# A change to a kernel

A Trainium2 kernel in raw Bass. Each change is traced through the code before it is run; then its result is given, and at the end why.

## The inputs

From the reference program:

~~~python
kernel_name = 'mk_conv_seq_d4_conv_nchw256_r4_bf6723'
~~~

The reference program's inputs, by name, type and shape:

~~~text
x: float32 [16, 64, 32, 32]
L0_conv_w_qkv: float32 [768, 64]
L0_conv_w_proj: float32 [64, 256]
L0_conv_b_proj: float32 [64]
L0_conv_g1: float32 [64]
L0_conv_beta1: float32 [64]
L0_conv_g2: float32 [64]
L0_conv_beta2: float32 [64]
L0_conv_w1: float32 [256, 64]
L0_conv_b1: float32 [256]
L0_conv_w2: float32 [64, 256]
L0_conv_b2: float32 [64]
L1_conv_w1: float32 [64, 64, 3, 3]
L1_conv_g1: float32 [64]
L1_conv_b1: float32 [64]
L1_conv_m1: float32 [64]
L1_conv_v1: float32 [64]
L1_conv_w2: float32 [64, 64, 3, 3]
L1_conv_g2: float32 [64]
L1_conv_b2: float32 [64]
L1_conv_m2: float32 [64]
L1_conv_v2: float32 [64]
L2_conv_weight: float32 [1, 64, 1, 1]
L2_conv_bias: float32 [1, 64, 1, 1]
L3_conv_ln_w: float32 [64]
L3_conv_ln_b: float32 [64]
L3_conv_W_in: float32 [256, 64]
L3_conv_conv_w: float32 [128, 4]
L3_conv_conv_b: float32 [128]
L3_conv_W_x: float32 [36, 128]
L3_conv_W_dt: float32 [128, 4]
L3_conv_b_dt: float32 [128]
L3_conv_A_log: float32 [128, 16]
L3_conv_Dp: float32 [128]
L3_conv_W_out: float32 [64, 128]
~~~

## The kernel

This version passes the check below. Parts that the changes do not touch are left out, as marked.

~~~python
from contextlib import ExitStack
import concourse.bass as bass
from concourse import mybir
ALU = mybir.AluOpType
ACT = mybir.ActivationFunctionType
F32 = mybir.dt.float32
BF16 = mybir.dt.bfloat16
AX_X = mybir.AxisListType.X
P = 128
NB, C, IMG = 16, 64, 32
S = IMG * IMG
HALF = S // 2
PAIRS = NB // 2
EPS = 1e-5
DMA = 16
HEADS, DH = 8, 32
INNER = HEADS * DH
GH = P // DH
GROUPS = HEADS // GH
SCALE = float(DH) ** -0.5
KB = S // P
FLIGHT = 4
def for_both_images(vector):
    return vector.rearrange("(a c o) -> a c o", a=1, o=1).broadcast_to([2, C, 1])
def layer_norm_phase(nc, sem, x_d, gain, shift, mean_m, out_d):
    with ExitStack() as ctx:
        sb = lambda name, shape, dt=F32: ctx.enter_context(nc.sbuf_tensor(name, shape, dt))
# ... lines 28 to 35 left out
        stats = [ctx.enter_context(nc.psum_tensor(f"ln_stats{u}", [P, S], F32)) for u in range(FLIGHT)]
# ... lines 37 to 44 left out
        ROUNDS = PAIRS // FLIGHT
        @block.sync
        def _(sp):
            def load(i, u):
                sp.wait_ge(xc_done, FLIGHT * i + u + 1)
                sp.dma_start(x[:, u, :], xv[bass.ds(FLIGHT * i + u, 1)].rearrange("a p s -> (a p) s")).then_inc(x_in[u // 2], DMA)
            sp.dma_start(mm[:], mean_m).then_inc(consts_in, DMA)
            for u in range(FLIGHT):
                load(0, u)
            for n, v in enumerate((gain, shift)):
                sp.dma_start(gb[:, n:n + 1], for_both_images(v)).then_inc(consts_in, DMA)
            with sp.Fori(1, ROUNDS) as i:
                for u in range(FLIGHT):
                    load(i, u)
# ... lines 59 to 107 left out
        def _(pool):
            pool.sem_inc(xn_free, FLIGHT)
            with pool.Fori(0, ROUNDS) as i:
                for u in range(FLIGHT):
                    pool.wait_ge(xn_done, FLIGHT * i + u + 1)
                    pool.dma_start(ov[bass.ds(FLIGHT * i + u, 1)].rearrange("a p s -> (a p) s"), xn[:, u, :])\
                        .then_inc(stored[u // 2], DMA)
                    if u % 2:
                        pool.wait_ge(stored[u // 2], 2 * (i + 1) * DMA)
                        pool.sem_inc(xn_free, 2)
def attention_phase(nc, sem, xn_d, wqkvT, ident_bf, attn_d):
    NG = NB * GROUPS
    STEPS = 2 * KB
    LATE = 3
    SUMMED = 4
    SLOTS = 3
    extra = {0: [("q", 0), ("k", 0)], 1: [("q", 1), ("k", 1), ("den", 1)], 4: [("turn", 1)], 6: [("v", 0), ("v", 1)],
             9: [("den", 0)], 12: [("turn", 0)]}
    MADE_AHEAD = ("q", "k", "v")
    def max_quad(s):
        return (0, STEPS - LATE + s) if s < LATE else (1, s - LATE)
    def executed(stage, kind, which, s):
        ahead = kind in MADE_AHEAD or (kind == "turn" and which == 0) or (kind == "max" and s >= LATE)
        if stage == "lead":
            return ahead
        if stage == "last":
            return not ahead
        return not (stage == "first" and kind == "den" and which == 1)
    def period_units(stage):
        found, at = [], 0
        for s in range(STEPS):
            plan = [("max", h) for h in (0, 1)] + extra.get(s, []) + [("max", h) for h in (2, 3)]
            for kind, which in plan:
                if executed(stage, kind, which, s):
                    found.append((s, kind, which, at % SLOTS))
                at += 1
        return found
    UNITS = {stage: period_units(stage) for stage in ("lead", "first", "mid", "last")}
    N_MAX = {stage: sum(u[1] == "max" for u in us) for stage, us in UNITS.items()}
    N_EXTRA = {stage: len(us) - N_MAX[stage] for stage, us in UNITS.items()}
    def stage_before(stage, grp):
        if stage == "first":
            return "lead"
        return "first" if isinstance(grp, int) and grp == 1 else "mid"
    def counted_before(n, grp):
        if isinstance(grp, int) and grp <= 0:
            return n["lead"] * (grp + 1)
        return n["lead"] + n["first"] + n["mid"] * (grp - 1)
    def unit_count(stage, grp, unit):
        is_max = unit[1] == "max"
        same = [u for u in UNITS[stage] if (u[1] == "max") == is_max]
        return counted_before(N_MAX if is_max else N_EXTRA, grp) + same.index(unit) + 1
    def unit_of(stage, kind, which, s=None):
        return next(u for u in UNITS[stage] if u[1:3] == (kind, which) and s in (None, u[0]))
    def same_bank_before(stage, grp, unit):
        at = UNITS[stage].index(unit)
        for u in reversed(UNITS[stage][:at]):
            if u[3] == unit[3]:
                return stage, grp, u
        if stage == "lead":
            return None
        was = stage_before(stage, grp)
        return was, grp - 1, [u for u in UNITS[was] if u[3] == unit[3]][-1]
    with ExitStack() as ctx:
        sb = lambda name, shape, dt=F32: ctx.enter_context(nc.sbuf_tensor(name, shape, dt))
        ps = lambda name, shape: ctx.enter_context(nc.psum_tensor(name, shape, F32))
        xn = sb("at_xn", [P, S])
        w = sb("at_w", [P, 3 * INNER])
        ident = sb("at_ident", [P, P], BF16)
        ones = sb("at_ones", [P, P])
        ones_bf = sb("at_ones_bf", [P, P], BF16)
        QT = sb("at_QT", [P, 2, S])
        KT = sb("at_KT", [P, 2, S])
        QH = sb("at_QH", [P, 2, S], BF16)
        KH = sb("at_KH", [P, 2, S], BF16)
        V = sb("at_V", [P, 2, KB, P])
        probs = sb("at_probs", [P, KB, GH, HALF])
        prob_sums = sb("at_prob_sums", [P, 2, GH, HALF])
        pmax = sb("at_pmax", [P, 2, KB, GH])
        negm = sb("at_negm", [P, KB, GH, DH], BF16)
        nrow = sb("at_nrow", [P, 2, HALF], BF16)
        lden = sb("at_lden", [P, HALF])
        rden = sb("at_rden", [P, HALF])
        att = sb("at_att", [P, 2, HALF])
        sc = ps("at_sc", [P, GH, HALF])
        ring = ps("at_ring", [P, SLOTS, HALF])
        O = ps("at_O", [P, HALF])
        names = ("consts_in", "consts_set", "xn_in", "max_ready", "max_done", "extra_ready", "extra_done", "cast_done",
                 "negm_done", "sc_ready", "exp_done", "pv_done", "pool_sums", "lden_done", "rden_done", "od_free")
        (consts_in, consts_set, xn_in, max_ready, max_done, extra_ready, extra_done, cast_done, negm_done, sc_ready,
         exp_done, pv_done, pool_sums, lden_done, rden_done, od_free) = (sem(f"at_{n}") for n in names)
        att_stored = [sem(f"at_att_stored{n}") for n in range(2)]
        block = ctx.enter_context(nc.Block())
        def hs(h):
            return slice(h * HALF, (h + 1) * HALF)
        def blk(k):
            return slice(k * P, (k + 1) * P)
        def head(h):
            return slice(h * DH, (h + 1) * DH)
        def first_groups(grp):
            return isinstance(grp, int) and grp <= 0
        def image_loop(eng, period):
            period(0, 0, "first")
            period(1, 1, "mid")
            with eng.Fori(1, NB - 1) as i:
                for g in range(GROUPS):
                    period(GROUPS * i + g, g, "mid")
            period(NG - 2, 0, "mid")
            period(NG - 1, 1, "last")
        @block.sync
        def _(sp):
            for rows in (slice(0, C), slice(C, P)):
                sp.dma_start(w[rows, :], wqkvT).then_inc(consts_in, DMA)
            sp.dma_start(ident[:], ident_bf).then_inc(consts_in, DMA)
            def load_x(b):
                for rows in (slice(0, C), slice(C, P)):
                    sp.dma_start(xn[rows, :], xn_d[bass.ds(b, 1)].rearrange("a c s -> (a c) s")).then_inc(xn_in, DMA)
            def store(b, g, half):
                sp.wait_ge(od_free, 2 * (GROUPS * b + g) + half + 1)
                sp.dma_start(attn_d[bass.ds(b, 1), g * P:(g + 1) * P, hs(half)].rearrange("a c s -> (a c) s"),
                             att[:, half, :]).then_inc(att_stored[half], DMA)
            def image(b, stage):
                if stage != "first":
                    store(b - 1, 1, 1)
                if stage != "last":
                    at = "first" if stage == "first" else "mid"
                    sp.wait_ge(extra_ready, unit_count(at, GROUPS * b, unit_of(at, "v", 1)))
                    load_x(b + 1)
                store(b, 0, 0)
                store(b, 0, 1)
                store(b, 1, 0)
            load_x(0)
            image(0, "first")
            with sp.Fori(1, NB - 1) as i:
                image(i, "mid")
            image(NB - 1, "last")
            store(NB - 1, 1, 1)
            for half in range(2):
                sp.wait_ge(att_stored[half], NG * DMA)
        @block.tensor
        def _(pe):
            pe.wait_ge(consts_in, 3 * DMA)
            pe.wait_ge(consts_set, 3)
            def wait_for_bank(stage, grp, unit):
                before = same_bank_before(stage, grp, unit)
                if before:
                    pe.wait_ge(max_done if before[2][1] == "max" else extra_done, unit_count(*before))
            def maxima(stage, grp, par, s, heads):
                later, quad = max_quad(s)
                if not executed(stage, "max", heads[0], s):
                    return
                p = par if later == 0 else 1 - par
                if quad == 0 and heads[0] == 0:
                    pe.wait_ge(cast_done, 2 * (grp + later) + 2)
                for h in heads:
                    unit = unit_of(stage, "max", h, s)
                    wait_for_bank(stage, grp, unit)
                    nc.tensor.matmul(ring[:, unit[3], :], QH[head(h), p, blk(quad // 2)], KH[head(h), p, hs(quad % 2)],
                                     start=True, stop=True).then_inc(max_ready, 1)
            def project(stage, grp, par, half):
                if not executed(stage, "q", half, 0):
                    return
                if half == 0 and par == 1:
                    pe.wait_ge(xn_in, (grp + 3) * DMA)
                units = [unit_of(stage, kind, half) for kind in "qk"]
                for n, unit in enumerate(units):
                    wait_for_bank(stage, grp, unit)
                    rows = slice(n * C, (n + 1) * C)
                    at = n * INNER + (1 - par) * P
                    nc.tensor.matmul(ring[:, unit[3], :], w[rows, at:at + P], xn[rows, hs(half)],
                                     start=True, stop=True).then_inc(extra_ready, 1)
            def values_projected(stage, grp, par):
                if not executed(stage, "v", 0, 6):
                    return
                units = [unit_of(stage, "v", n) for n in range(2)]
                for unit in units:
                    wait_for_bank(stage, grp, unit)
                at = 2 * INNER + (1 - par) * P
                for k in range(KB):
                    n = k % 2
                    rows = slice(n * C, (n + 1) * C)
                    m = nc.tensor.matmul(ring[:, units[n][3], blk(k // 2)], xn[rows, blk(k)], w[rows, at:at + P],
                                         start=True, stop=True)
                    if k >= KB - 2:
                        m.then_inc(extra_ready, 1)
            def turn(stage, grp, half):
                if not executed(stage, "turn", half, 0):
                    return
                unit = unit_of(stage, "turn", half)
                wait_for_bank(stage, grp, unit)
                pe.wait_ge(negm_done, 2 * (grp + 1 - half) + half + 1)
                for k in range(KB // 2):
                    m = nc.tensor.matmul(ring[:, unit[3], blk(k)], negm[:, half * KB // 2 + k, :, :].rearrange("p h d -> p (h d)"),
                                         ident[:], start=True, stop=True)
                m.then_inc(extra_ready, 1)
            def denominators(stage, grp, half):
                if not executed(stage, "den", half, 0):
                    return
                unit = unit_of(stage, "den", half)
                wait_for_bank(stage, grp, unit)
                pe.wait_ge(pool_sums, SUMMED * (2 * (grp - half) + half + 1))
                srcs = [probs[:, k, :, :] for k in range(SUMMED + 1, KB)] + [prob_sums[:, half, :, :]]
                for n, src in enumerate(srcs):
                    for h in range(GH):
                        m = nc.tensor.matmul(ring[head(h), unit[3], :], ones[:, head(h)], src[:, h, :],
                                             start=(n == 0), stop=(n == len(srcs) - 1))
                m.then_inc(extra_ready, 1)
            def scores(stage, grp, par, s):
                half, kb = divmod(s, KB)
                if kb == 0:
                    at = stage if half else stage_before(stage, grp)
                    pe.wait_ge(extra_done, unit_count(at, grp if half else grp - 1, unit_of(at, "turn", half)))
                for h in range(GH):
                    if h % 2 == 0 and not (stage == "first" and s == 0):
                        pe.wait_ge(exp_done, 2 * (STEPS * grp + s - 1) + h // 2 + 1)
                    nc.tensor.matmul(sc[:, h, :], KT[head(h), par, blk(kb)], QT[head(h), par, hs(half)], start=True, stop=False)
                for h in range(GH):
                    row = slice(h * DH, h * DH + 1)
                    m = nc.tensor.matmul(sc[:, h, :], ones_bf[row, :], nrow[row, half, :], start=False, stop=True)
                    if h % 2:
                        m.then_inc(sc_ready, 1)
            def values(grp, par, s):
                half, kb = divmod(s, KB)
                if kb == 0 and not (isinstance(grp, int) and grp == 0 and half == 0):
                    pe.wait_ge(od_free, 2 * grp + half)
                for h in range(GH):
                    m = nc.tensor.matmul(O[head(h), :], V[:, par, kb, head(h)], probs[:, kb, h, :],
                                         start=(kb == 0), stop=(kb == KB - 1))
                m.then_inc(pv_done, 1)
            def period(grp, par, stage):
                for s in range(STEPS):
                    if stage != "lead":
                        scores(stage, grp, par, s)
                    maxima(stage, grp, par, s, (0, 1))
                    if s < 2:
                        project(stage, grp, par, s)
                    if s % KB == 1 and stage != "lead":
                        denominators(stage, grp, 1 - s // KB)
                    if s == 4 or s == 12:
                        turn(stage, grp, 1 if s == 4 else 0)
                    if s == 6:
                        values_projected(stage, grp, par)
                    if stage != "lead":
                        if s == 0:
                            if stage != "first":
                                values(grp - 1, 1 - par, STEPS - 1)
                        elif s % KB == 2:
                            values(grp, par, s - 2)
                            values(grp, par, s - 1)
                        elif s % KB != 1:
                            values(grp, par, s - 1)
                    maxima(stage, grp, par, s, (2, 3))
                if stage == "last":
                    pe.wait_ge(exp_done, 2 * STEPS * NG)
                    values(grp, par, STEPS - 1)
                    D = ring[:, 0, :]
                    pe.wait_ge(max_done, counted_before(N_MAX, grp) + N_MAX["last"])
                    pe.wait_ge(extra_done, counted_before(N_EXTRA, grp) + N_EXTRA["last"])
                    pe.wait_ge(pool_sums, SUMMED * 2 * NG)
                    srcs = [probs[:, k, :, :] for k in range(SUMMED + 1, KB)] + [prob_sums[:, 1, :, :]]
                    for n, src in enumerate(srcs):
                        for h in range(GH):
                            m = nc.tensor.matmul(D[head(h), :], ones[:, head(h)], src[:, h, :],
                                                 start=(n == 0), stop=(n == len(srcs) - 1))
                    m.then_inc(extra_ready, 1)
            pe.wait_ge(xn_in, 2 * DMA)
            period(-1, 1, "lead")
            image_loop(pe, period)
        @block.scalar
        def _(act):
            nc.scalar.preload_act_table_set("natural_log_exp_and_others")
            def take(stage, grp, unit, to, func=ACT.Copy):
                act.wait_ge(extra_ready, unit_count(stage, grp, unit))
                nc.scalar.activation(to, ring[:, unit[3], :], func).then_inc(extra_done, 1)
            def reciprocal(count):
                act.wait_ge(extra_done, count)
                nc.scalar.activation(rden[:], lden[:], ACT.Exp, scale=-1.0).then_inc(rden_done, 1)
            def period(grp, par, stage):
                for s in range(STEPS):
                    half, kb = divmod(s, KB)
                    if stage != "lead":
                        if not (stage == "first" and half == 0):
                            act.wait_ge(pv_done, STEPS * grp + s - KB + 1)
                            if kb <= SUMMED:
                                act.wait_ge(pool_sums, SUMMED * (2 * grp + half - 1) + max(kb, 1))
                        for pair in range(2):
                            act.wait_ge(sc_ready, 2 * (STEPS * grp + s) + pair + 1)
                            two = slice(2 * pair, 2 * pair + 2)
                            nc.scalar.activation(probs[:, kb, two, :].rearrange("p h q -> p (h q)"),
                                                 sc[:, two, :].rearrange("p h q -> p (h q)"), ACT.Exp,
                                                 scale=SCALE).then_inc(exp_done, 1)
                    for kind, which in extra.get(s, []):
                        if not executed(stage, kind, which, s):
                            continue
                        unit = unit_of(stage, kind, which)
                        if kind in "qk":
                            take(stage, grp, unit, {"q": QT, "k": KT}[kind][:, 1 - par, hs(which)])
                        elif kind == "v":
                            if which == 0 and stage != "lead" and stage != "first":
                                act.wait_ge(pv_done, STEPS * grp)
                            take(stage, grp, unit, V[:, 1 - par, which::2, :])
                        elif kind == "turn":
                            take(stage, grp, unit, nrow[:, which, :])
                        else:
                            if not (stage == "first"):
                                act.wait_ge(rden_done, 2 * (grp - which) + which)
                            take(stage, grp, unit, lden[:], ACT.Ln)
                            if not (stage == "first"):
                                act.wait_ge(od_free, 2 * (grp - which) + which)
                            reciprocal(unit_count(stage, grp, unit))
                if stage == "last":
                    count = counted_before(N_EXTRA, grp) + N_EXTRA["last"] + 1
                    act.wait_ge(extra_ready, count)
                    act.wait_ge(rden_done, 2 * NG - 1)
                    nc.scalar.activation(lden[:], ring[:, 0, :], ACT.Ln).then_inc(extra_done, 1)
                    act.wait_ge(od_free, 2 * NG - 1)
                    reciprocal(count)
            period(-1, 1, "lead")
            image_loop(act, period)
        @block.vector
        def _(dve):
            nc.vector.memset(ones[:], 1.0).then_inc(consts_set, 1)
            nc.vector.memset(ones_bf[:], 1.0).then_inc(consts_set, 1)
            nc.vector.memset(negm[:], 0.0).then_inc(consts_set, 1)
            dve.wait_ge(consts_set, 3)
            def reduce(stage, grp, s, heads):
                if not executed(stage, "max", heads[0], s):
                    return
                _, quad = max_quad(s)
                for h in heads:
                    unit = unit_of(stage, "max", h, s)
                    dve.wait_ge(max_ready, unit_count(stage, grp, unit))
                    nc.vector.tensor_reduce(pmax[:, quad % 2, quad // 2, h:h + 1], ring[:, unit[3], :], AX_X, ALU.max,
                                            negate=True).then_inc(max_done, 1)
            def combine(stage, grp, s, half):
                if not executed(stage, "turn", half, s):
                    return
                dve.wait_ge(max_done, unit_count(stage, grp, unit_of(stage, "max", 3, s)))
                four = slice(half * KB // 2, (half + 1) * KB // 2)
                nc.vector.tensor_tensor(negm[:, four, :, 0], pmax[:, 0, four, :], pmax[:, 1, four, :], ALU.min)\
                    .then_inc(negm_done, 1)
            def cast(stage, grp, par):
                if not executed(stage, "q", 0, 0):
                    return
                for kind, src, to in (("q", QT, QH), ("k", KT, KH)):
                    dve.wait_ge(extra_done, unit_count(stage, grp, unit_of(stage, kind, 1)))
                    nc.vector.tensor_copy(to[:, 1 - par, :], src[:, 1 - par, :]).then_inc(cast_done, 1)
            def normalise(grp, half):
                dve.wait_ge(rden_done, 2 * grp + half + 1)
                dve.wait_ge(pv_done, STEPS * grp + KB * (half + 1))
                if not (isinstance(grp, int) and grp == 0):
                    dve.wait_ge(att_stored[half], grp * DMA)
                nc.vector.tensor_tensor(att[:, half, :], rden[:], O[:], ALU.mult).then_inc(od_free, 1)
            def period(grp, par, stage):
                for s in range(STEPS):
                    if s == 2 and stage not in ("lead", "first"):
                        normalise(grp - 1, 1)
                    if s == KB + 2 and stage != "lead":
                        normalise(grp, 0)
                    reduce(stage, grp, s, (0, 1))
                    if s == 2:
                        cast(stage, grp, par)
                    reduce(stage, grp, s, (2, 3))
                    if s == LATE - 1:
                        combine(stage, grp, s, 1)
                    if s == LATE + KB - 1:
                        combine(stage, grp, s, 0)
                if stage == "last":
                    normalise(grp, 1)
            period(-1, 1, "lead")
            image_loop(dve, period)
        @block.gpsimd
        def _(pool):
            def period(grp, par, stage):
                for half in range(2):
                    for k in range(1, SUMMED + 1):
                        pool.wait_ge(exp_done, 2 * (STEPS * grp + KB * half + k) + 2)
                        if k > 1:
                            pool.wait_ge(pool_sums, SUMMED * (2 * grp + half) + k - 1)
                        before = probs[:, 0, :, :] if k == 1 else prob_sums[:, half, :, :]
                        nc.gpsimd.tensor_tensor(prob_sums[:, half, :, :], before, probs[:, k, :, :], ALU.add).then_inc(pool_sums, 1)
            image_loop(pool, period)
def feed_forward_conv_phase(nc, sem, attn_d, x_d, wpT, b_proj, g2, beta2, w1T, b1, w2T, b2, mean_m,
                            c1, bn1, c2, bn2, out_d, total):
    ROUNDS = PAIRS // 2
    FF = w1T.shape[1]
    M = FF // P
    PADDED = IMG + 2
    KH = 3
    with ExitStack() as ctx:
        sb = lambda name, shape, dt=F32: ctx.enter_context(nc.sbuf_tensor(name, shape, dt))
        mm = sb("fc_mm", [P, P])
        wp = sb("fc_wp", [P, GROUPS, C])
        w1 = sb("fc_w1", [P, 2, FF])
        w2 = sb("fc_w2", [P, M, C])
        cw = sb("fc_cw", [P, 2, 2 * KH, C])
        cols = sb("fc_cols", [P, 12])
        b1c = sb("fc_b1c", [P, M])
        bn = sb("fc_bn", [P, 8])
        eps = sb("fc_eps", [P, 1])
        acc = sb("fc_acc", [P, 2])
        att = sb("fc_att", [P, 2, 2, GROUPS, S])
        x = sb("fc_x", [P, 2, S])
        y = sb("fc_y", [P, 2, S])
# ... lines 512 to 521 left out
        A = [ctx.enter_context(nc.psum_tensor(f"fc_A{u}", [P, S], F32)) for u in range(2)]
        B = [ctx.enter_context(nc.psum_tensor(f"fc_B{u}", [P, S], F32)) for u in range(2)]
# ... lines 524 to 538 left out
        N_MATRICES, N_VECTORS = 1 + 2 + 2 * 3, M + len(vectors)
        def hs(h):
            return slice(h * HALF, (h + 1) * HALF)
        def first(t, u, b):
            return t[0:C, u, b, 1:1 + IMG, 1:1 + IMG]
        def second(t, u, b):
            return t[C:P, u, b, 1:1 + IMG, 0:IMG]
        def lines(h):
            return slice(h * IMG // 2, (h + 1) * IMG // 2)
        def rows(b):
            return slice(b * C, (b + 1) * C)
        def img(t):
            return t.rearrange("p (r c) -> p r c", c=IMG)
        def passes(eng, a_pass):
            with eng.Fori(0, ROUNDS - 1) as i:
                a_pass((i, 0), (i, 1))
                a_pass((i, 1), (i + 1, 0))
            a_pass((ROUNDS - 1, 0), (ROUNDS - 1, 1))
            a_pass((ROUNDS - 1, 1), None)
        @block.sync
        def _(sp):
            sp.dma_start(wp[:], wpT.rearrange("(g p) c -> p g c", p=P)).then_inc(first_in, DMA)
            sp.dma_start(mm[:], mean_m).then_inc(first_in, DMA)
            def load(i, u):
                sp.wait_ge(y_done, 2 * i + u + 1)
                sp.wait_ge(proj_done, 2 * i + u + 1)
                for b in range(2):
                    for g in range(GROUPS):
                        sp.dma_start(att[:, u, b, g, :], av[bass.ds(2 * i + u, 1), b, g].rearrange("a q s -> (a q) s"))\
                            .then_inc(in_sem[u], DMA)
                sp.dma_start(x[:, u, :], xv[bass.ds(2 * i + u, 1)].rearrange("a p s -> (a p) s")).then_inc(in_sem[u], DMA)
# ... lines 570 to 573 left out
            for n, c in enumerate((c1, c2)):
                taps = c.rearrange("i (y x) o -> i y x o", y=KH)
                for x_tap, to in enumerate((cw[0:C, n, 0:KH, :], cw[C:P, n, 0:KH, :], cw[0:C, n, KH:, :])):
                    sp.dma_start(to, taps[:, :, x_tap, :]).then_inc(consts_in, DMA)
            load(0, 1)
            with sp.Fori(1, ROUNDS) as i:
# ... lines 580 to 582 left out
        def _(pe):
            pe.sem_inc(proj_done, 2)
            pe.wait_ge(first_in, 2 * DMA)
            def statistics(dst, src, u, done):
                for h in range(2):
                    m = nc.tensor.matmul(dst[u][:, hs(h)], mm[:], src[:, u, hs(h)], start=True, stop=True)
                m.then_inc(done, 1)
            def conv(dst, src, n, u, h):
                for t in range(2 * KH):
                    y0, x0 = h * IMG // 2 + t % KH, 2 * (t // KH)
                    for b in range(2):
                        m = nc.tensor.matmul(dst[u][rows(b), hs(h)], cw[:, n, t, :],
                                             src[:, u, b, y0:y0 + IMG // 2, x0:x0 + IMG],
                                             start=(t == 0), stop=(t == 2 * KH - 1))
                return m
            def project(i, u):
                pe.wait_ge(in_sem[u], (i + 1) * (2 * GROUPS + 1) * DMA)
                pe.wait_ge(c1_done, 4 * i + 2 * u + 2)
                for h in range(2):
                    for g in range(GROUPS):
                        for b in range(2):
                            m = nc.tensor.matmul(A[u][rows(b), hs(h)], wp[:, g, :], att[:, u, b, g, hs(h)],
                                                 start=(g == 0), stop=(g == GROUPS - 1))
                m.then_inc(proj_done, 1)
            def means(i, u):
                pe.wait_ge(y_done, 2 * i + u + 3)
                statistics(B, y, u, mean_done)
            def variances(i, u):
                pe.wait_ge(sq_done, 2 * i + u + 1)
                statistics(A, sq, u, var_done)
            def hidden(i, u):
                pe.wait_ge(yn_done, 2 * i + u + 1)
                for t in range(2 * M):
                    dst = (B, A)[t % 2]
                    if t > 1:
                        pe.wait_ge(relu_done, (2 * i + u) * 2 * M + t - 1)
                    for h in range(2):
                        m = nc.tensor.matmul(dst[u][:, hs(h)], w1[:, t // M, (t % M) * P:(t % M + 1) * P], yn[:, u, hs(h)],
                                             start=True, stop=True)
                    m.then_inc(ff1_done, 1)
            def second_layer(i, u):
                pe.wait_ge(relu_done, (2 * i + u + 1) * 2 * M)
                for h in range(2):
                    for m in range(M):
                        for b in range(2):
                            k = nc.tensor.matmul(B[u][rows(b), hs(h)], w2[:, m, :], hid[:, u, b, m, hs(h)],
                                                 start=(m == 0), stop=(m == M - 1))
                k.then_inc(ff2_done, 1)
# ... lines 631 to 667 left out
            def squares(i, u):
                act.wait_ge(yc_done, 2 * i + u + 1)
                nc.scalar.activation(sq[:, u, :], yc[:, u, :], ACT.Square).then_inc(sq_done, 1)
            def deviations_and_hidden(i, u):
                act.wait_ge(var_done, 2 * i + u + 1)
                nc.scalar.activation(rstd[:, u, :], A[u][:], ACT.Ln, bias=eps[:]).then_inc(ln_done, 1)
                act.wait_ge(ln_done, 2 * i + u + 1)
                nc.scalar.activation(rstd[:, u, :], rstd[:, u, :], ACT.Exp, scale=-0.5).then_inc(rstd_done, 1)
                for t in range(2 * M):
                    act.wait_ge(ff1_done, (2 * i + u) * 2 * M + t + 1)
                    nc.scalar.activation(hid[:, u, t // M, t % M, :], (B, A)[t % 2][u][:], ACT.Relu,
                                         bias=b1c[:, t % M:t % M + 1]).then_inc(relu_done, 1)
            def pad(i, u):
                act.wait_ge(y2_done, 2 * i + u + 1)
                for b in range(2):
                    m = nc.scalar.activation(first(pad1, u, b), img(y2[rows(b), u, :]), ACT.Copy)
                m.then_inc(pad1_first, 1)
            def relu_conv1(i, u, h):
                act.wait_ge(conv1_done, 4 * i + 2 * u + h + 1)
                for b in range(2):
                    m = nc.scalar.activation(first(pad2, u, b)[:, lines(h), :], img(A[u][rows(b), :])[:, lines(h), :],
                                             ACT.Relu, bias=bn[rows(b), 2:3], scale=bn[rows(b), 1:2])
                m.then_inc(c1_done, 1)
# ... lines 691 to 709 left out
        def _(dve):
# ... lines 711 to 714 left out
            for n in range(2):
                nc.vector.memset(cw[C:P, n, KH:, :], 0.0).then_inc(cleared, 1)
            nc.vector.memset(total[:], 0.0).then_inc(total_done, 2)
            for n in range(2):
# ... lines 719 to 727 left out
            def add_x(i, u):
                dve.wait_ge(proj_done, 2 * i + u + 3)
                nc.vector.scalar_tensor_tensor(out=y[:, u, :], in0=A[u][:], scalar=cols[:, 0:1], in1=x[:, u, :],
                                               op0=ALU.add, op1=ALU.add).then_inc(y_done, 1)
            def centre(i, u):
                dve.wait_ge(mean_done, 2 * i + u + 1)
                nc.vector.tensor_tensor(yc[:, u, :], y[:, u, :], B[u][:], ALU.subtract).then_inc(yc_done, 1)
            def scale(i, u):
                dve.wait_ge(rstd_done, 2 * i + u + 1)
                nc.vector.tensor_tensor(yn[:, u, :], yc[:, u, :], rstd[:, u, :], ALU.mult).then_inc(xhat_done, 1)
                dve.wait_ge(xhat_done, 2 * i + u + 1)
                nc.vector.tensor_scalar(yn[:, u, :], yn[:, u, :], cols[:, 1:2], cols[:, 2:3], ALU.mult, ALU.add)\
                    .then_inc(yn_done, 1)
            def add_y(i, u):
                dve.wait_ge(ff2_done, 2 * i + u + 1)
                nc.vector.scalar_tensor_tensor(out=y2[:, u, :], in0=B[u][:], scalar=cols[:, 3:4],
                                               in1=y[:, u, :], op0=ALU.add, op1=ALU.add).then_inc(y2_done, 1)
                dve.wait_ge(y2_done, 2 * i + u + 1)
                for b in range(2):
                    m = nc.vector.tensor_copy(second(pad1, u, b), img(y2[rows(b), u, :]))
                m.then_inc(pad1_second, 1)
            def copy_conv1(i, u, h):
                dve.wait_ge(c1_done, 4 * i + 2 * u + h + 5)
                for b in range(2):
                    m = nc.vector.tensor_copy(second(pad2, u, b)[:, lines(h), :], first(pad2, u, b)[:, lines(h), :])
                m.then_inc(pad2_second, 1)
# ... lines 754 to 789 left out
def whitening_phase(nc, sem, x_d, total, pair_m, mask_m, ident_m, centred, wm):
    NC, ITERATIONS = 16, 5
    ROUNDS = PAIRS // 2
    with ExitStack() as ctx:
        sb = lambda name, shape, dt=F32: ctx.enter_context(nc.sbuf_tensor(name, shape, dt))
# ... lines 795 to 809 left out
        turned = [ctx.enter_context(nc.psum_tensor(f"wh_turned{u}", [P, S], F32)) for u in range(2)]
        product = [ctx.enter_context(nc.psum_tensor(f"wh_product{u}", [P, P], F32)) for u in range(2)]
        small = ctx.enter_context(nc.psum_tensor("wh_small", [P, P], F32))
# ... lines 813 to 819 left out
        def _(sp):
            sp.dma_start(pm[:], pair_m).then_inc(consts_in, DMA)
            sp.dma_start(mask[:], mask_m).then_inc(consts_in, DMA)
            sp.dma_start(ident[:], ident_m).then_inc(consts_in, DMA)
            with sp.Fori(0, ROUNDS) as i:
                for u in range(2):
                    sp.wait_ge(xc_done, 2 * i + u + 1)
                    sp.dma_start(x[:, u, :], xv[bass.ds(2 * i + u, 1)].rearrange("a p s -> (a p) s")).then_inc(x_in[u], DMA)
# ... lines 828 to 846 left out
            def product_of(a, b, after, n=P):
                pe.wait_ge(dve_step, after)
                nc.tensor.matmul(small[:, 0:n], a, b, start=True, stop=True).then_inc(pe_step, 1)
# ... lines 850 to 875 left out
        def _(dve):
            nc.vector.memset(gram[:], 0.0).then_inc(gram_done, 2)
            dve.wait_ge(mean_sum, 1)
            nc.vector.tensor_scalar(mean[:], small[:, 0:1], 1.0 / (NB * S), None, ALU.mult).then_inc(mean_done, 1)
            dve.wait_ge(mean_done, 1)
            dve.sem_inc(xc_done, 2)
# ... lines 882 to 903 left out
            dve.wait_ge(dve_step, 5)
            nc.vector.tensor_reduce(col[:, 0:1], diag[:], AX_X, ALU.add).then_inc(dve_step, 1)
            dve.wait_ge(pe_step, 3)
            nc.vector.reciprocal(col[:, 1:2], small[:, 0:1]).then_inc(dve_step, 1)
# ... lines 908 to 923 left out
def whiten_norm_phase(nc, sem, x, wm, weight, bias, ln_w, ln_b, mean_m, xw_d, xn_d):
    ROUNDS = PAIRS // FLIGHT
    with ExitStack() as ctx:
        sb = lambda name, shape, dt=F32: ctx.enter_context(nc.sbuf_tensor(name, shape, dt))
# ... lines 928 to 935 left out
        bank = [ctx.enter_context(nc.psum_tensor(f"wn_bank{u}", [P, S], F32)) for u in range(FLIGHT)]
# ... lines 937 to 945 left out
        def _(sp):
            for n, v in enumerate((weight, bias, ln_w, ln_b)):
                sp.dma_start(cols[:, n:n + 1], for_both_images(v)).then_inc(consts_in, DMA)
            sp.dma_start(mm[:], mean_m).then_inc(consts_in, DMA)
            for dst in (xw_d, xn_d):
                sp.dma_start(dst[NB], x[0:C, 0, :]).then_inc(filled, DMA)
            sp.wait_ge(filled, 2 * DMA)
        @block.tensor
# ... lines 954 to 1003 left out
        def _(pool):
            pool.sem_inc(free, FLIGHT)
            with pool.Fori(0, ROUNDS) as i:
                for u in range(FLIGHT):
                    pool.wait_ge(xn_done, FLIGHT * i + u + 1)
                    for dst, src in ((xw_d, xw), (xn_d, xn)):
                        pool.dma_start(view(dst)[bass.ds(FLIGHT * i + u, 1)].rearrange("a p s -> (a p) s"), src[:, u, :])\
                            .then_inc(stored[u // 2], DMA)
                    if u % 2:
                        pool.wait_ge(stored[u // 2], 4 * (i + 1) * DMA)
                        pool.sem_inc(free, 2)
def state_space_phase(nc, sem, xn_d, xw_d, w_inT, conv_w, conv_b, w_xT, w_dtT, b_dt, a_log, d_p, w_outT,
                      select_m, ident_m, out_d):
    DI, KC = conv_w.shape
    N = a_log.shape[1]
    R = w_dtT.shape[0]
    assert DI == P and 2 * N == 32
    DEPTH = 4
    assert N % DEPTH == 0
    with ExitStack() as ctx:
        sb = lambda name, shape, dt=F32: ctx.enter_context(nc.sbuf_tensor(name, shape, dt))
        ps = lambda name: ctx.enter_context(nc.psum_tensor(name, [P, S], F32))
# ... lines 1026 to 1064 left out
        block = ctx.enter_context(nc.Block())
        def hs(h):
            return slice(h * HALF, (h + 1) * HALF)
        TURN = 3
        LEAD = DEPTH - 2
        AT_X, AT_CONV, AT_Z, AT_BC, AT_REST, AT_MID, AT_DT, AT_LOW, AT_DELTA = 3, 4, 8, 9, 10, 11, 12, 12, 13
        def loop_steps(b, par):
            return [(b, par, n) for n in range(TURN, N)] + [(b + 1, 1 - par, n) for n in range(TURN)]
        def ahead(b, par, n, k):
            return (b, par, n + k) if n + k < N else (b + 1, 1 - par, n + k - N)
        @block.sync
        def _(sp):
            def load(dst, src, b, done):
                sp.dma_start(dst, src[bass.ds(b, 1)].rearrange("a c s -> (a c) s")).then_inc(done, DMA)
            sp.dma_start(w_in[0:C, :], w_inT).then_inc(xn_in, DMA)
            load(xn[0:C, :], xn_d, 0, xn_in)
# ... lines 1081 to 1090 left out
            def store(b):
                sp.wait_ge(res_done, b + 2)
                sp.dma_start(out_d[bass.ds(b, 1)].rearrange("a c s -> (a c) s"), res[:]).then_inc(stored, DMA)
            def image(b, par):
                sp.wait_ge(gate_done, b + 1)
                load(xn[0:C, :], xn_d, b + 1, xn_in)
                if not isinstance(b, int) or b:
                    store(b - 1)
                    sp.wait_ge(stored, b * DMA)
                    sp.sem_inc(res_free, 1)
                load(xw[:, 1 - par, :], xw_d, b + 1, xw_in)
# ... lines 1102 to 1107 left out
            store(NB - 1)
            sp.wait_ge(stored, NB * DMA)
            sp.wait_ge(xw_in, (NB + 1) * DMA)
        @block.tensor
        def _(pe):
# ... lines 1113 to 1138 left out
            def spread(dst, first, b, par, n):
                for h in range(2):
                    m = nc.tensor.matmul(dst[:, hs(h)], select[:, first + n, :], bc[0:3 * 2 * N, par, hs(h)],
                                         start=True, stop=True)
                return m
            def spread_b(b, par, n):
                if n == 0:
                    pe.wait_ge(low_done, b + 1)
                pe.wait_ge(b_copied, b * N + n + 1)
                spread(Bp, 0, b, par, n).then_inc(b_ready, 1)
            def add_state(b, par, n):
                pe.wait_ge(seen_done, b * N + n + 2)
                if n == 0:
                    pe.wait_ge(y_step, 2 * b + 1)
                for h in range(2):
                    m = nc.tensor.matmul(Y[:, hs(h)], ident[:], seen[:, n % DEPTH, hs(h)], start=(n == 0), stop=(n == N - 1))
                m.then_inc(y_ready, 1)
            def step(b, par, n):
                spread_b(*ahead(b, par, n, LEAD + 1))
                pe.wait_ge(seen_done, b * N + n + 1)
                spread(Cp, N, b, par, n).then_inc(c_ready, 1)
                for at, k in ((AT_X, 0), (AT_Z, 1), (AT_BC, 2), (AT_DT, 3)):
                    if n == at:
                        unit(b + 1, 1 - par, k)
# ... lines 1163 to 1190 left out
            def take_x(b):
                act.wait_ge(aux_ready, 4 * b + 1)
                act.wait_ge(conv_step, KC * b + 1)
                nc.scalar.activation(xpad[:, KC - 1:], aux[:], ACT.Copy).then_inc(xpad_done, 1)
            def gates(b, par):
                act.wait_ge(aux_ready, 4 * b + 2)
                nc.scalar.activation(gate[:, par, :], aux[:], ACT.Silu).then_inc(gate_done, 1)
                act.wait_ge(conv_step, KC * (b + 1) + 1)
                nc.scalar.activation(u_in[:, par, :], cv[1][:], ACT.Silu).then_inc(u_done, 1)
                nc.scalar.preload_act_table_set("natural_log_exp_and_others")
            def take_dt(b):
                act.wait_ge(aux_ready, 4 * b + 3)
                nc.scalar.activation(dt[2 * N:2 * N + R, :], aux[2 * N:2 * N + R, :], ACT.Copy).then_inc(dt_done, 1)
            def middles(b, par):
                act.wait_ge(rest_done, b + 1)
                nc.scalar.activation(bc_mid[:], bc_rest[:], ACT.Copy).then_inc(mid_done, 1)
                nc.scalar.activation(bc[2 * N:4 * N, par, :], bc_rest[:], ACT.Copy).then_inc(mid_done, 1)
            def softplus(b):
                act.wait_ge(aux_ready, 4 * b + 4)
                if not isinstance(b, int):
                    act.wait_ge(delta_done, b)
                nc.scalar.activation(lin[:], aux[:], ACT.Identity, bias=cols[:, 1:2]).then_inc(lin_done, 1)
                act.wait_ge(lin_done, b + 1)
                nc.scalar.activation(soft[0][:], lin[:], ACT.Abs).then_inc(abs_done, 1)
                act.wait_ge(abs_done, b + 1)
                nc.scalar.activation(soft[0][:], soft[0][:], ACT.Exp, scale=-1.0).then_inc(exp_done, 1)
                act.wait_ge(exp_done, b + 1)
                nc.scalar.activation(soft[1][:], soft[0][:], ACT.Ln, bias=1.0).then_inc(soft_done, 1)
# ... lines 1219 to 1226 left out
            def copy_b(b, par, n):
                act.wait_ge(b_ready, b * N + n + 1)
                act.wait_ge(drive_done, b * N + n + 1)
                nc.scalar.activation(bsb[:, n % DEPTH, :], Bp[:], ACT.Copy).then_inc(b_copied, 1)
            def make_decay(b, par, n):
                if n == 0:
                    act.wait_ge(delta_done, b + 1)
                act.wait_ge(state_done, b * N + n + 1)
                nc.scalar.activation(decay[:, n % DEPTH, :], delta[:, par, :], ACT.Exp, scale=a_neg[:, n:n + 1])\
                    .then_inc(decay_done, 1)
# ... lines 1237 to 1260 left out
        def _(dve):
# ... lines 1262 to 1270 left out
            def conv(b, k):
                dve.wait_ge(conv_step, KC * b + k + 1)
                if k == 0:
                    dve.wait_ge(xpad_done, b + 1)
                    if not isinstance(b, int):
                        dve.wait_ge(u_done, b)
                    nc.vector.tensor_scalar(cv[0][:], xpad[:, 0:S], cw[:, 0:1], cols[:, 0:1], ALU.mult, ALU.add)\
                        .then_inc(conv_step, 1)
                else:
                    nc.vector.scalar_tensor_tensor(out=cv[k % 2][:], in0=xpad[:, k:k + S], scalar=cw[:, k:k + 1],
                                                   in1=cv[1 - k % 2][:], op0=ALU.mult, op1=ALU.add).then_inc(conv_step, 1)
            def high(b, par):
                dve.wait_ge(aux_ready, 4 * b + 3)
                nc.vector.tensor_copy(bc[0:2 * N, par, :], aux[0:2 * N, :]).then_inc(hi_done, 1)
            def take_rest(b, par):
                dve.wait_ge(hi_done, b + 1)
                nc.vector.tensor_tensor(bc_rest[:], aux[0:2 * N, :], bc[0:2 * N, par, :], ALU.subtract).then_inc(rest_done, 1)
            def low(b, par):
                dve.wait_ge(mid_done, 2 * b + 2)
                nc.vector.tensor_tensor(bc[4 * N:6 * N, par, :], bc_rest[:], bc_mid[:], ALU.subtract).then_inc(low_done, 1)
            def steps_of(b, par):
                dve.wait_ge(soft_done, b + 1)
                nc.vector.scalar_tensor_tensor(out=delta[:, par, :], in0=lin[:], scalar=0.0, in1=soft[1][:],
                                               op0=ALU.max, op1=ALU.add).then_inc(delta_done, 1)
                dve.wait_ge(delta_done, b + 1)
            for k in range(KC):
# ... lines 1297 to 1303 left out
            def scan(b, par, n):
                dve.wait_ge(decay_done, b * N + n + 1)
                dve.wait_ge(drive_done, b * N + n + 1 + DEPTH)
                nc.vector.tensor_tensor_scan(state[:, n % 2, :], decay[:, n % DEPTH, :], drive[:, n % DEPTH, :], 0.0,
                                             ALU.mult, ALU.add).then_inc(state_done, 1)
            def see(b, par, n):
                dve.wait_ge(state_done, b * N + n + 1 + DEPTH)
                dve.wait_ge(c_ready, b * N + n + 1)
                dve.wait_ge(y_ready, b * N + n + 1)
                nc.vector.tensor_tensor(seen[:, n % DEPTH, :], state[:, n % 2, :], Cp[:], ALU.mult).then_inc(seen_done, 1)
            def finish(b, par, n):
                if n == 0:
                    dve.wait_ge(y_ready, (b + 1) * N + DEPTH)
                    nc.vector.scalar_tensor_tensor(out=yv[0][:], in0=u_in[:, par, :], scalar=cols[:, 2:3], in1=Y[:],
                                                   op0=ALU.mult, op1=ALU.add).then_inc(y_step, 1)
                    dve.wait_ge(y_step, 2 * b + 2)
                    nc.vector.tensor_tensor(yv[1][:], yv[0][:], gate[:, par, :], ALU.mult).then_inc(y_step, 1)
                if n == 2:
                    dve.wait_ge(out_ready, b + 1)
                    dve.wait_ge(res_free, b + 1)
                    dve.wait_ge(xw_in, (b + 1) * DMA)
                    nc.vector.tensor_tensor(res[:], xw[:, par, :], aux[0:C, :], ALU.add).then_inc(res_done, 1)
            def prepare(b, par, n):
                for k in range(KC):
                    if n == AT_CONV + k:
                        conv(b, k)
                if n == AT_BC:
                    high(b, par)
                if n == AT_REST:
                    take_rest(b, par)
                if n == AT_LOW:
                    low(b, par)
                if n == AT_DELTA:
                    steps_of(b, par)
# ... lines 1338 to 1354 left out
            def make_drive(b, par, n):
                if n == 0:
                    pool.wait_ge(du_done, b + 1)
                pool.wait_ge(b_copied, b * N + n + 2)
                pool.wait_ge(state_done, b * N + n + 1)
                nc.gpsimd.tensor_tensor(drive[:, n % DEPTH, :], du[:, par, :], bsb[:, n % DEPTH, :], ALU.mult).then_inc(drive_done, 1)
            def make_du(b, par):
                pool.wait_ge(delta_done, b + 1)
                pool.wait_ge(u_done, b + 1)
                nc.gpsimd.tensor_tensor(du[:, par, :], delta[:, par, :], u_in[:, par, :], ALU.mult).then_inc(du_done, 1)
            def step(b, par, n):
                make_drive(*ahead(b, par, n, LEAD))
# ... lines 1367 to 1378 left out
def conv_transformer_ssm(nc, a, out):
    with ExitStack() as ctx:
        def sem(name):
            return ctx.enter_context(nc.semaphore(name))
        def scratch(name, shape):
            return nc.dram_tensor(name, shape, F32, kind="Internal").ap()
# ... lines 1385 to 1389 left out
        total = ctx.enter_context(nc.sbuf_tensor("total", [P, 1], F32))
        wm = ctx.enter_context(nc.sbuf_tensor("wm", [P, P], F32))
# ... lines 1392 to 1398 left out
        with nc.sbuf_tensor("x_centred", [P, PAIRS, S], F32) as centred:
# ... lines 1400 to 1405 left out
def kernel(**inputs):
# ... lines 1407 to 1424 left out
    arrays["select_m"] = np.repeat(np.tile(np.eye(32), (3, 1))[:, :, None], P, axis=2).astype(ml_dtypes.bfloat16)
    nc = bacc.Bacc("TRN2", target_bir_lowering=False, num_devices=1)
    sent, args = {}, {}
    for name, v in arrays.items():
        v = np.ascontiguousarray(v)
        sent[f"in_{name}"] = v
        args[name] = nc.dram_tensor(f"in_{name}", v.shape, mybir.dt.from_np(v.dtype), kind="ExternalInput").ap()
    out = nc.dram_tensor("out", (NB, C, IMG, IMG), F32, kind="ExternalOutput").ap()
# ... lines 1433 to 1436 left out
~~~

## The check

Each version is built for the chip and then run in the instruction-level simulator with its race detector on. The run must end, and the outputs must be finite and agree with the reference within bounds. A version can fail by a data race, a semaphore race, a deadlock, NaN or inf, wrong values, a read of memory that it has not written, or a refusal by the build. The simulator fills memory that was never written with NaN and refuses most reads of bytes that still belong to an earlier tile. The race detector takes semaphore waits and drains, with what follows from them, as order. Queue order serves between TensorE's matmuls and transposes, except in the row-tile case below; on another engine it does not order a compute instruction's write after an earlier compute instruction's read, whatever the distance. It also counts as data races, when nothing orders them, two engines on one PSUM bank and 32-partition quadrant, reads included; two matmuls from different row tiles of one tiling mode into one bank and quadrant; and two Pool instructions in which different Q7 cores both read or both write the same 16 partitions, the cores being counted from each operand's start partition. A wait on an engine's compute instruction covers its earlier compute instructions. Most reads of SBUF or PSUM bytes last written under another tensor's name are refused, padding included.

## Change 1, to the kernel above

~~~diff
--- before.py
+++ after.py
@@ -183,7 +183,7 @@
         V = sb("at_V", [P, 2, KB, P])
         probs = sb("at_probs", [P, KB, GH, HALF])
         prob_sums = sb("at_prob_sums", [P, 2, GH, HALF])
-        pmax = sb("at_pmax", [P, 2, KB, GH])
+        pmax = sb("at_pmax", [P, KB, GH, 2])
         negm = sb("at_negm", [P, KB, GH, DH], BF16)
         nrow = sb("at_nrow", [P, 2, HALF], BF16)
         lden = sb("at_lden", [P, HALF])
@@ -206,12 +206,14 @@
             return slice(h * DH, (h + 1) * DH)
         def first_groups(grp):
             return isinstance(grp, int) and grp <= 0
+        def casts(grp, kind, which):
+            return 4 * (grp + 1) + 2 * which + "qk".index(kind) + 1
         def image_loop(eng, period):
             period(0, 0, "first")
             period(1, 1, "mid")
-            with eng.Fori(1, NB - 1) as i:
-                for g in range(GROUPS):
-                    period(GROUPS * i + g, g, "mid")
+            with eng.Fori(0, NB // 2 - 1) as i:
+                for g in range(2 * GROUPS):
+                    period(2 * GROUPS * i + GROUPS + g, g % GROUPS, "mid")
             period(NG - 2, 0, "mid")
             period(NG - 1, 1, "last")
         @block.sync
@@ -238,8 +240,9 @@
                 store(b, 1, 0)
             load_x(0)
             image(0, "first")
-            with sp.Fori(1, NB - 1) as i:
-                image(i, "mid")
+            with sp.Fori(0, NB // 2 - 1) as i:
+                for n in range(2):
+                    image(2 * i + 1 + n, "mid")
             image(NB - 1, "last")
             store(NB - 1, 1, 1)
             for half in range(2):
@@ -252,13 +255,15 @@
                 before = same_bank_before(stage, grp, unit)
                 if before:
                     pe.wait_ge(max_done if before[2][1] == "max" else extra_done, unit_count(*before))
+                    if before[2][1] in "qk":
+                        pe.wait_ge(cast_done, casts(before[1], *before[2][1:3]))
             def maxima(stage, grp, par, s, heads):
                 later, quad = max_quad(s)
                 if not executed(stage, "max", heads[0], s):
                     return
                 p = par if later == 0 else 1 - par
                 if quad == 0 and heads[0] == 0:
-                    pe.wait_ge(cast_done, 2 * (grp + later) + 2)
+                    pe.wait_ge(cast_done, 4 * (grp + later) + 4)
                 for h in heads:
                     unit = unit_of(stage, "max", h, s)
                     wait_for_bank(stage, grp, unit)
@@ -437,21 +442,21 @@
                 for h in heads:
                     unit = unit_of(stage, "max", h, s)
                     dve.wait_ge(max_ready, unit_count(stage, grp, unit))
-                    nc.vector.tensor_reduce(pmax[:, quad % 2, quad // 2, h:h + 1], ring[:, unit[3], :], AX_X, ALU.max,
+                    nc.vector.tensor_reduce(pmax[:, quad // 2, h, quad % 2:quad % 2 + 1], ring[:, unit[3], :], AX_X, ALU.max,
                                             negate=True).then_inc(max_done, 1)
             def combine(stage, grp, s, half):
                 if not executed(stage, "turn", half, s):
                     return
                 dve.wait_ge(max_done, unit_count(stage, grp, unit_of(stage, "max", 3, s)))
                 four = slice(half * KB // 2, (half + 1) * KB // 2)
-                nc.vector.tensor_tensor(negm[:, four, :, 0], pmax[:, 0, four, :], pmax[:, 1, four, :], ALU.min)\
-                    .then_inc(negm_done, 1)
-            def cast(stage, grp, par):
-                if not executed(stage, "q", 0, 0):
+                nc.vector.tensor_reduce(negm[:, four, :, 0], pmax[:, four, :, :], AX_X, ALU.min).then_inc(negm_done, 1)
+            def cast(stage, grp, par, which):
+                if not executed(stage, "q", which, which):
                     return
-                for kind, src, to in (("q", QT, QH), ("k", KT, KH)):
-                    dve.wait_ge(extra_done, unit_count(stage, grp, unit_of(stage, kind, 1)))
-                    nc.vector.tensor_copy(to[:, 1 - par, :], src[:, 1 - par, :]).then_inc(cast_done, 1)
+                for kind, to in (("q", QH), ("k", KH)):
+                    unit = unit_of(stage, kind, which)
+                    dve.wait_ge(extra_done, unit_count(stage, grp, unit))
+                    nc.vector.tensor_copy(to[:, 1 - par, hs(which)], ring[:, unit[3], :]).then_inc(cast_done, 1)
             def normalise(grp, half):
                 dve.wait_ge(rden_done, 2 * grp + half + 1)
                 dve.wait_ge(pv_done, STEPS * grp + KB * (half + 1))
@@ -465,8 +470,8 @@
                     if s == KB + 2 and stage != "lead":
                         normalise(grp, 0)
                     reduce(stage, grp, s, (0, 1))
-                    if s == 2:
-                        cast(stage, grp, par)
+                    if s < 2:
+                        cast(stage, grp, par, s)
                     reduce(stage, grp, s, (2, 3))
                     if s == LATE - 1:
                         combine(stage, grp, s, 1)
~~~

### Trace

1. The diff, hunk by hunk.
- Hunk 1: `pmax` becomes `[P, KB, GH, 2]`, 64 fp32 per partition as before.
- Hunk 2: new `casts`; `image_loop` runs `Fori(0, 7)` with 4 periods a trip.
- Hunk 3: the sync loop runs `Fori(0, 7)` with two images a trip.
- Hunk 4: `wait_for_bank` gains a `cast_done` wait after a q or k unit; the `cast_done` wait in `maxima` becomes `4 * (grp + later) + 4`.
- Hunk 5: `reduce` writes the new layout; `combine` becomes a `tensor_reduce`; `cast` reads `ring` in PSUM and writes halves of `QH`, `KH`.
- Hunk 6: `cast` is called at s = 0 and 1 instead of s = 2.

2. Loops. GROUPS = 2, NG = 32. The group index `4 * i + 2 + g` gives 2..5 at i = 0, 14..17 at i = 3, 26..29 at i = 6; parity `g % 2` equals group parity. The old loop covered 2..29 too. Sync images `2 * i + 1 + n` run 1, 2 up to 13, 14, as before. Every group and image is met once.

3. Banks. A period has 64 max units and 10 extras, 74 positions, slot `at % 3`.
- s = 0: max0→0, max1→1, q0→2, k0→0, max2→1, max3→2.
- s = 1: max0→0, max1→1, q1→2, k1→0, den1→1, max2→2, max3→0.
- s = 15: positions 70..73 give slots 1, 2, 0, 1.
Each slot is 512 fp32, one bank.

4. `cast_done` count. Four increments a period in the order q0, k0, q1, k1, from "lead" (grp = -1); "last" has none. `casts(-1, "q", 0)` = 1, `casts(-1, "k", 1)` = 4, `casts(0, "q", 0)` = 5, `casts(30, "k", 1)` = 128, the total. `maxima` reaches quad 0 at s = 3 with later = 1: `4 * grp + 8` is 4 for lead, 8 for grp 0, 128 for grp 30, all four casts of that period. Only VectorE increments it, so each value has one meaning.

5. Do ScalarE and VectorE meet on one ring bank? `cast` waits `dve.wait_ge(extra_done, unit_count(stage, grp, unit))`, met when `take` of that unit completes, since ScalarE alone increments `extra_done` in unit order. The matmul is ordered through `act.wait_ge(extra_ready, ...)`. The next matmul on the bank now waits for both readers: max3 at s = 0 waits for q0's cast, max0 at s = 1 for k0's, max2 at s = 1 for q1's, max3 at s = 1 for k1's. In lead, q1 follows q0 on slot 2 and k1 follows k0 on slot 0, with waits 1 and 2; max2 at s = 3 (position 19, slot 1) has no predecessor, and max1 (18, slot 0) and max0 (17, slot 2) wait 4 and 3. Later ScalarE reads of a bank follow its next matmul. The PSUM side is closed.

6. Deadlock? At s = 0 VectorE runs reduce(0, 1), casts q0 and k0, reduce(2, 3). TensorE issues `project` before `maxima` (2, 3), and k0 needs only the reduce of max0, which precedes the casts. ScalarE takes q0 after its exps of step 0, which wait on `scores` (issued first), `pv_done` and `pool_sums` of earlier steps. At s = 1, `project` precedes `denominators`, and `extra[1]` takes q1, k1 before den1, whose wait `od_free >= 2 * grp - 1` was given at s = 10 of the previous period. `values(grp - 1, ..., 15)` waits on nothing new. No cycle appears.

7. Does the earlier cast overwrite `QH`/`KH` while TensorE still reads them? In period grp the cast writes parity `1 - par`. Its readers are the maxima for group grp - 1: period grp - 2 at s ≥ 3 (`p = 1 - par` there) and period grp - 1 at s < 3. All stand before `project` of period grp on TensorE. The Trainium skill, "PSUM — Partial Sum Buffer", states that matmuls start and complete in program order; the cast waits on that projection through `extra_ready` and `extra_done`. The maxima at s = 0..2 of period grp read parity `par`, other bytes. In lead parity 0 is written in both halves before the wait for 4 at s = 3; "first" at s < 3 reads parity 0 as well. No unwritten read.

8. Removed with the old `cast`: the VectorE wait on `extra_done` for q1, k1 at s = 2, and its reads of `QT`, `KT`. The same waits now stand at s = 1, earlier in the queue, so everything from s = 2 on keeps them. `scores` gets `QT`, `KT` through its own `extra_done` wait on the turn unit, which follows the takes.

9. `pmax` against `combine`, both on VectorE, where queue order does not order a write after a read. Quad goes to block `quad // 2`, element `quad % 2`. `combine` half 1 at s = 2 reads blocks 4..7 (quads 8..15, written at s = 11..15 and 0..2) after waiting on max3 of s = 2. The next write there is quad 8 at s = 11. TensorE `scores` at s = 8 waits on the take of turn 1, which follows `pe.wait_ge(negm_done, ...)` at s = 4; the s = 11 reduce waits on `max_ready` after that. Half 0 at s = 10 reads blocks 0..3; turn 0 waits on `negm_done` at s = 12; the next write is s = 3 of the following period. The neighbouring reduces at s = 3 and s = 11 write the other four blocks. The elements per head are interleaved but distinct, as adjacent heads were before.

10. Values and operands. The minimum over the last axis of two negated maxima equals the old `min` of two tensors; input `[P, 4, 4, 2]` reduces to output `[P, 4, 4]`, matching `negm[:, four, :, 0]`. Input is fp32 SBUF, output bf16 SBUF, element aligned. The question is a builder check on low-precision accumulation for a bf16 reduce output: a minimum selects one value and accumulates nothing, and the Trainium skill does not say what the builder checks here. The cast reads one PSUM input in fp32 and writes bf16 to SBUF; the access table of the PSUM page lets VectorE read PSUM at any dtype. The values equal those copied into `QT`, `KT`.

11. Loop body. The trip doubles to four periods: about 300 matmuls a period on TensorE plus waits. That changes code length, not counts; wait values stay affine in `i`, and `isinstance(grp, int)` is false inside the loop as before, so `stage_before` gives "mid" for group 2 onward, correct since group 1 is "mid".

12. Weighing. Counts, bank hand-over, deadlock and overwrite checks all close. The riskiest new access is the VectorE read `ring[:, unit[3], :]` in `cast`, closed before by `dve.wait_ge(extra_done, unit_count(stage, grp, unit))` and after by `pe.wait_ge(cast_done, casts(before[1], *before[2][1:3]))`. The residual risk is a build refusal of the bf16-output reduce, which the printed lines do not establish. The version is expected to pass.

Verdict before the run: it passes the check (chance of passing: 77 in 100).

### Result

The version passed the check. It also gave the right result on a Trainium2 chip.

## Why change 1 passed

A near version failed with a data race:

~~~text
PsumBankConflict: PSUM bank conflict (core 0): Activation READ(at_ring) and the earlier DVE READ(at_ring) both use PSUM bank 6, partitions 0-31, and nothing orders them: the earlier instruction is DVE instruction #29 and engine Activation is only synchronized with DVE instructions through #28.
Prior Instruction I-6865 : DVE TensorCopy wait:S[at_extra_ready]>=1 out=[dt.bfloat16@at_QH_set:[[2048, 128], [1, 512]]] in=[dt.float32@at_ring_set+1024:[[1536, 128], [1, 512]]]  update:S[at_cast_done]++1
[cut]
~~~

From that version to this one:

~~~diff
--- before.py
+++ after.py
@@ -456,5 +456,5 @@
                 for kind, to in (("q", QH), ("k", KH)):
                     unit = unit_of(stage, kind, which)
-                    dve.wait_ge(extra_ready, unit_count(stage, grp, unit))
+                    dve.wait_ge(extra_done, unit_count(stage, grp, unit))
                     nc.vector.tensor_copy(to[:, 1 - par, hs(which)], ring[:, unit[3], :]).then_inc(cast_done, 1)
             def normalise(grp, half):
~~~

The weak place is the new `cast`, which reads the q or k unit straight from `ring`, the bank that ScalarE's `take` also reads. The rule comes from the Trainium skill, "PSUM — Partial Sum Buffer": two engines on one bank and quadrant collide even when both only read, and colliding readers mostly get wrong data. The message applies the same rule.

`dve.wait_ge(extra_done, unit_count(stage, grp, unit))` keeps the two reads apart, because `take` increments `extra_done` on completion. Afterwards, `pe.wait_ge(cast_done, casts(before[1], *before[2][1:3]))` holds back the next matmul on that bank.

The near version waited on `extra_ready`, which the matmul increments. `take` waits on the same count, so both readers were released together. The message shows the DVE side as I-6865, `wait:S[at_extra_ready]>=1`, reading `at_ring_set+1024` (slot 2, 2 × 512 elements) into `at_QH`. That is the first unit, q half 0 of "lead". The Activation read is likely `take` of that unit; the message is cut before naming it. The near version on a chip: not run.

In the kernel before the change, `cast` read `QT` and `KT` in SBUF after an `extra_done` wait, so it shared no bank with `take`.

The trace in hindsight. The forecast was right. Step 5 decided it: it asked whether ScalarE and VectorE meet on one `ring` bank, closed that with the `extra_done` wait, and checked each following matmul's `cast_done` wait. Step 12 named that read as the riskiest, and it is the access on which the near version failed. The slots, the `cast_done` total of 128 and the groups 2..29 recount correctly. The doubt of steps 10 and 12 is settled: the build accepted the `tensor_reduce` with `ALU.min` into bf16 `negm`. No step rested on left-out lines.

To carry over. When a change gives one matmul's result in a PSUM bank and 32-partition quadrant a second reader on another engine, check that it waits for the first reader's completion rather than only for the matmul's. Check also that the next matmul into that bank waits for both readers.
